# A change to a kernel

A Trainium2 kernel in raw Bass. Each change is traced through the code before it is run; then its result is given, and at the end why.

## The inputs

From the reference program:

~~~python
kernel_name = 'mk_gnn_preln_d4_gnn_r32_2ffb07'
~~~

The reference program's inputs, by name, type and shape:

~~~text
x: float32 [3125, 64]
src: int32 [103125]
dst: int32 [103125]
edge_type_16: int32 [103125]
edge_type_8: int32 [103125]
edge_weight1: float32 [103125, 1]
node_type_4: int32 [3125]
L0_gnn_weight: float32 [8, 64, 64]
L0_gnn_h_bias: float32 [64]
L0_gnn_loop_weight: float32 [64, 64]
L1_gnn_weight: float32 [16, 64, 64]
L2_gnn_weight1: float32 [64, 64]
L2_gnn_weight2: float32 [64, 64]
L3_gnn_Wk: float32 [4, 64, 64]
L3_gnn_Wq: float32 [4, 64, 64]
L3_gnn_Wv: float32 [4, 64, 64]
L3_gnn_Wa: float32 [4, 64, 64]
L3_gnn_rel_att: float32 [4, 8, 16, 16]
L3_gnn_rel_msg: float32 [4, 8, 16, 16]
L3_gnn_rel_pri: float32 [4, 8]
~~~

## The kernel

This version passes the check below. Parts that the changes do not touch are left out, as marked.

~~~python
from contextlib import ExitStack
import concourse.bass as bass
from concourse import mybir
P = 128
F32 = mybir.dt.float32
F16 = mybir.dt.float16
BF16 = mybir.dt.bfloat16
I32 = mybir.dt.int32
ALU = mybir.AluOpType
ACT = mybir.ActivationFunctionType
AX_X = mybir.AxisListType.X
N = 3125
E = 103125
D = 64
NW = -(-N // P)
NP = NW * P
NB = NW + 1
EC = -(-E // P)
CB = -(-NB // 7) * 7
LASTP = E - (P - 1) * EC
LASTN = N - (NW - 1) * P
T = 832
assert T >= EC + NW and T % 32 == 0 and EC // 32 * 32 < EC < EC // 32 * 32 + 32 and EC % 32 < 16
REC = 4
RB = 31
assert EC % (2 * RB) == 0
G = 16
MAXLOC = float(P)
FLAG = 2.0 ** 100
COLS = 2 * T
AW = 68
WPB = 7
ACC0 = 4
BANK = 512
SCRATCH = 17 * T
ACC_BANKS = -(-NW // WPB)
SW = -(-NW // 2)
AC = SW * P
DW = D + 1
WIDE = 8
WB = 4
PARTS = ((0, 7), (7, 13), (13, 19), (19, 25))
HALVES = ((0, 2 * WPB), (2 * WPB, NW))
RING = 64
TAIL = EC % 16
R0, R1, R3 = 8, 16, 8
NT = 4
H, HS = 4, 16
EPS = 1e-5
FAR = 1.0e30
def acc_at(w):
    return (w // WPB) * BANK + ACC0 + (w % WPB) * AW
class Steps:
    def __init__(self, engine, sem):
        self.engine, self.sem, self.done, self.at, self.per = engine, sem, 0, None, 0
    def after(self, instruction):
        self.then(instruction)
        self.wait()
    def then(self, instruction):
        instruction.then_inc(self.sem, 1)
        self.done += 1
    def wait(self, but=0):
        now = self.done - but if self.at is None else self.at * self.per + (self.done - but)
        self.engine.wait_ge(self.sem, now)
    def enter(self, index, per, first=0):
        self.at, self.per, self.entered = index, per, self.done
        self.done -= first * per
    def leave(self, turns, first=0):
        assert self.done + first * self.per - self.entered == self.per, (self.done, self.entered, self.per)
        self.at, self.done = None, self.entered + self.per * turns
class Group:
    def __init__(self, turn, half):
        self.turn, self.half, self.n = turn, half, turn * 2 + half
    def next(self):
        return Group(self.turn + self.half, 1 - self.half)
    def prev(self):
        return Group(self.turn - (1 - self.half), 1 - self.half)
    def second(self):
        return isinstance(self.n, int) and self.n == 1
def gnn_kernel(nc, x, src, dst, edge_type_16, edge_type_8, edge_weight1, node_type_4, w0, bias0,
               loop0, w1, w2a, w2b, wk, wq, wv, wa, rel_att, rel_msg, rel_pri, out):
    table0 = nc.dram_tensor("table0", [NP * R0, D], F32, kind="Internal").ap()
    table1 = nc.dram_tensor("table1", [NP * R1, D], F32, kind="Internal").ap()
    counts = nc.dram_tensor("counts", [2 * NW, P, AC], F32, kind="Internal").ap()
    table3 = nc.dram_tensor("table3", [NP * R3, 2 * D], F32, kind="Internal").ap()
    records = nc.dram_tensor("records", [T * P, REC], I32, kind="Internal").ap()
    resorted = nc.dram_tensor("resorted", [EC * P, REC], I32, kind="Internal").ap()
    squares = [nc.dram_tensor(f"square{i}", [P, P], F32, kind="Internal").ap() for i in range(2)]
    locals_t = nc.dram_tensor("locals_t", [T, P], BF16, kind="Internal").ap()
    sizes = nc.dram_tensor("sizes", [P, 1], F32, kind="Internal").ap()
    split_sums = nc.dram_tensor("split_sums", [NP + COLS, AW], F32, kind="Internal").ap()
    with ExitStack() as ctx:
        def sb(name, shape, dt=F32):
            return ctx.enter_context(nc.sbuf_tensor(name, shape, dt))
        def sem(name):
            return ctx.enter_context(nc.semaphore(name))
        acc = ctx.enter_context(nc.psum_tensor("acc", [P, ACC_BANKS * BANK], F32))
        work = ctx.enter_context(nc.psum_tensor("work", [P, 4 * BANK], F32))
        def bank(i):
            return work[:, i * BANK:(i + 1) * BANK]
        ident = sb("ident", [P, P])
        identb = sb("identb", [P, P], BF16)
        before = sb("before", [P, P])
# ... lines 104 to 133 left out
        def cut(n, dt=F32):
            a = scratch[:, spos[0]:spos[0] + n]
            spos[0] += n
            assert spos[0] <= SCRATCH
            return a.bitcast(dt) if dt != F32 else a
# ... lines 139 to 281 left out
        L = [Layer(n) for n in range(4)]
# ... lines 283 to 286 left out
        s_prod, s_own, s_ownT = sem("s_prod"), sem("s_own"), sem("s_ownT")
        s_gap, s_exp, s_exT, s_ex = sem("s_gap"), sem("s_exp"), sem("s_exT"), sem("s_ex")
        s_mask, s_inner, s_msg = sem("s_mask"), sem("s_inner"), sem("s_msg")
        s_sum, s_split = sem("s_sum"), sem("s_split")
        s_heads, s_runp, s_run, s_factor = sem("s_heads"), sem("s_runp"), sem("s_run"), sem("s_factor")
        s_ended, s_endp, s_endT = sem("s_ended"), sem("s_endp"), sem("s_endT")
        s_cleared, s_scattered, s_again = sem("s_cleared"), sem("s_scattered"), sem("s_again")
        HALF_T = T // 2
        ENDS = 3 * BANK + HALF_T
        W3 = 8 + 3 * H
        CHUNKS = QUADS = -(-NP // BANK)
        CHUNK = COLS // P
        RUNS = NP // P * AW
        TURNS = T // (2 * G)
# ... lines 301 to 313 left out
        def load_rows(sp, g):
            sp.dma_start(recs[:, bass.ds(g.n * G, G), :], records[bass.ds(g.n * (G * P), G * P), :].rearrange("(j p) r -> p j r", p=P)).then_inc(s_rows[g.half], 16)
        def store_table(sp, lay, table, width):
            rows = table.rearrange("(w p r) d -> w p (r d)", p=P, r=width // table.shape[1])
            for w in range(NW):
                sp.wait_ge(lay.taken[w % 2], w // 2 + 1)
                sp.dma_start(rows[w], piece(w, width)).then_inc(lay.stored[w % 4], 16)
                if lay is L[0] and w == 16:
                    sp.wait_ge(s_sorted, 1)
                    for h in range(2):
                        load_rows(sp, Group(0, h))
        def piece(w, width):
            if width == R0 * D:
                return evac[w % 2][:, w // 2 % 2 * width:(w // 2 % 2 + 1) * width]
            return (evac[0][:, :], evac[1][:, :], cs[:, :, :].rearrange("p w d -> p (w d)")[:, 0:width], scratch[:, SCRATCH - width:SCRATCH])[w % 4]
        def wait_stored(engine, lay):
            for i in range(4):
                engine.wait_ge(lay.stored[i], 16 * ((NW + 3 - i) // 4))
        def spread_sp(sp):
            for i in range(2):
                sp.wait_ge(s_located[i], 16 * ((T // G // 4 + 1 - i) // 2))
            sp.wait_ge(s_hm, CHUNKS)
            sp.dma_start(spread, locals_t[0:G, :].rearrange("g e -> (g e)").partition_broadcast(P)).then_inc(s_spread, 16)
            with sp.Fori(1, T // G) as n:
                sp.wait_ge(s_hotT, n)
                sp.sem_inc(sp_held, 1)
                sp.dma_start(spread, locals_t[bass.ds(n * G, G), :].rearrange("g e -> (g e)").partition_broadcast(P)).then_inc(s_spread, 16)
        def finish(sp):
            for g in range(NW // 8):
                sp.wait_ge(s_outx, g + 1)
                sp.dma_start(out[8 * g * P:8 * (g + 1) * P, :].rearrange("(w p) d -> p w d", p=P), xs[:, 8 * g:8 * g + 8, :]).then_inc(s_out, 16)
            sp.wait_ge(s_outx, NW // 8 + 1)
            sp.dma_start(out[(NW - 1) * P:N, :], xs[0:LASTN, NW - 1, :]).then_inc(s_out, 16)
            sp.wait_ge(s_out, 16 * (NW // 8 + 1))
        def load_group(sp, g):
            _, starts = nc.values_load_multi_w_load_instructions(
                start_i[0:1, bass.ds(g.n * G, G)], engines=[sp.engine], min_val=0, max_val=(T - 1) * P,
                skip_runtime_bounds_check_because="starts are sums of counts of edges")
            for k in range(G):
                sp.dma_start(item_recs[:, g.half * G + k, :], records[bass.ds(starts[k], P), :]).then_inc(s_recs[g.half], 16)
        def load_edges(sp, a, to, n, ahead):
            for rows in (slice(0, 7 * 16), slice(7 * 16, P - 1)):
                sp.dma_start(to[rows, :], a[rows.start * n + ahead:rows.stop * n + ahead].rearrange("(p c) -> p c", c=n)).then_inc(s_edges, 16)
            sp.dma_start(to[P - 1:P, 0:LASTP - ahead], a[(P - 1) * n + ahead:E].rearrange("(p c) -> p c", p=1)).then_inc(s_edges, 16)
        def late_weights(sp):
            sp.wait_ge(s_clear, 2)
# ... lines 360 to 374 left out
        def types(sp):
            sp.dma_start(types_i[:, 0:N], node_type_4.partition_broadcast(P)).then_inc(s_types, 16)
        def clear_sums(sp):
            for c in range(0, RUNS, 2 * P):
                n = min(2 * P, RUNS - c)
                sp.dma_start(split_sums[0:NP, :].rearrange("(p r) c -> p (r c)", p=P)[:, c:c + n], zeros[:, 0:2 * n].bitcast(F32)).then_inc(s_cleared, 16)
# ... lines 381 to 418 left out
        def counts_act(act, k):
# ... lines 420 to 423 left out
            for w in range(NW):
                to = keep[w % 2]
                _, (end,) = nc.values_load_multi_w_load_instructions(
                    ends[0:1, w:w + 1], engines=[act.engine], min_val=WIDE, max_val=T + WIDE,
                    skip_runtime_bounds_check_because="ends are counts of tiles, and WIDE")
                if w >= 2 or k > 0:
                    act.wait_ge(s_kept[w % 2], 16 * (w // 2 + k * ((NW + 1 - w % 2) // 2)))
# ... lines 431 to 438 left out
        def degrees_act(act, k, w):
            n_win = (SW, NW - SW)[k]
            for j in range(n_win):
                last = nc.scalar.activation(junk[:, :], keep[w % 2][:, j * P:(j + 1) * P], ACT.Copy, accum_out=degp[:, k * SW + j, w:w + 1])
                last.then_inc(s_degrees, 1)
                act.wait_ge(s_degrees, k * SW * NW + w * n_win + j + 1)
# ... lines 445 to 472 left out
        def quad_blocks(g):
            return range(max(0, 4 * g - 4), min(4 * g, T // G // 4))
        def flags_act(act, b):
            act.wait_ge(s_fourp, b + 1)
            if b >= 2:
                act.wait_ge(s_marked, b - 1)
                act.wait_ge(s_located[b % 2], 16 * (b // 2))
            nc.scalar.activation(evac[b % 2][0:D, 0:BANK // 2].bitcast(BF16), bank(2 + b % 2)[0:D, :], ACT.Copy, scale=FLAG).then_inc(s_fourT, 1)
            act.wait_ge(s_fourT, b + 1)
            act.dma_start(locals_t[b * 4 * G:(b + 1) * 4 * G, :].rearrange("(n j) e -> j n e", j=G),
                          evac[b % 2][0:D:H, 0:BANK // 2].bitcast(BF16).rearrange("q (n e) -> q n e", e=P)).then_inc(s_located[b % 2], 16)
# ... lines 484 to 498 left out
        def gather_group(pool, lay, table, q, many):
            for j in range(many):
                at = (q * G + j) * DW
                pool.indirect_dma_start(ring[:, at:at + D], None, table,
                                        bass.IndirectOffsetOnAxis(stage_row[q % 2][:, j:j + 1], 0)).then_inc(lay.gathered[q % 2], 16)
        def turn_pe(pe, turned, turned_sb, n_rows, source):
            for w in range(NW):
                if w % 4 == 0 and w >= 8:
                    pe.wait_ge(turned_sb, w // 4 - 1)
                if w == HALVES[1][0]:
                    pe.wait_ge(L[0].norm, 2)
                last = nc.tensor.transpose(bank((w // 4) % 2)[0:n_rows, (w % 4) * P:(w % 4 + 1) * P], source(w), ident[:, :])
                if w % 4 == 3 or w == NW - 1:
                    last.then_inc(turned, 1)
        def node_pe(pe, k):
# ... lines 514 to 533 left out
            pe.wait_ge(s_sizes, 1)
            nc.tensor.matmul(sizes_at(0, 1), falls[:, :], ones[:, 0:1], start=False, stop=False, skip_group_check=True).then_inc(s_tiles, 1)
            for w in range(NW):
                pe.wait_ge(lay.turned_sb, w // 4 + 1)
# ... lines 538 to 541 left out
                if w == NW - 1:
                    pe.wait_ge(s_sizes, 2)
                    nc.tensor.matmul(sizes_at(1, NB), totals[:, 0:NB], ones[:, 0:1], start=False, stop=False, skip_group_check=True).then_inc(s_tiles, 1)
                if w >= 2:
                    pe.wait_ge(lay.taken[w % 2], w // 2)
# ... lines 547 to 549 left out
                last.then_inc(lay.made, 1)
                last = nc.tensor.matmul(acc[:, acc_at(w):acc_at(w) + D], lhsT, loop_sb[:, :], start=False, stop=False, skip_group_check=True)
            last.then_inc(lay.summed, 1)
        def sizes_at(i, rows):
            b = ACC_BANKS - 1 if i == 0 else 0
            return acc[0:rows, b * BANK + ACC0 + WPB * AW + i:b * BANK + ACC0 + WPB * AW + i + 1]
        def clear_acc():
            for b in range(ACC_BANKS):
                nc.tensor.matmul(acc[:, b * BANK:(b + 1) * BANK], identb[:, :], zeros[:, :], start=True, stop=False, skip_group_check=True)
        def turn_pairs_pe(pe, lay):
            for p in range(SW):
                n = min(2, NW - 2 * p) * D
                if p % 4 == 0 and p >= 8:
                    pe.wait_ge(lay.turned_sb, p // 4 - 1)
                if p == HALVES[1][0] // 2:
                    pe.wait_ge(lay.norm, 2)
                last = nc.tensor.transpose(bank((p // 4) % 2)[0:n, (p % 4) * P:(p % 4 + 1) * P], hs[:, 2 * p:min(2 * p + 2, NW), :].rearrange("p w d -> p (w d)"), ident[:, :])
                if p % 4 == 3 or p == SW - 1:
                    last.then_inc(lay.turned, 1)
        def made(p, i):
            both = (work, acc)[p % 2]
            return both[:, i * 2 * BANK:(i + 1) * 2 * BANK]
# ... lines 572 to 587 left out
        def edge_pe(pe, k):
# ... lines 589 to 596 left out
            for b in range(4):
                last = nc.tensor.matmul(bank(b), identb[:, :], zeros[:, :], start=True, stop=False, skip_group_check=True)
            last.then_inc(lay.tile, WIDE)
            with pe.Fori(0, TURNS) as it:
                for h in range(2):
# ... lines 602 to 605 left out
                    for j in range(G):
# ... lines 607 to 611 left out
                        for s in range(n_win):
                            last = nc.tensor.matmul(bank(s // 4)[:, s % 4 * P:(s % 4 + 1) * P], wide[(h * G + j) % WIDE][:, s * P:(s + 1) * P], hotb[h][:, j, :],
                                                    start=False, stop=False, skip_group_check=True)
                        last.then_inc(lay.tile, 1)
                    _, slots = nc.values_load_multi_w_load_instructions(
# ... lines 617 to 620 left out
                    for j in range(G):
                        last = nc.tensor.matmul(acc[:, bass.ds(offs_[j], DW)], hot[h][:, j, :], ring[:, bass.ds(slots[j], DW)],
                                                start=False, stop=False, skip_group_check=True)
                    last.then_inc(lay.summed, 1)
            stop_acc(lay)
        def stop_acc(lay):
            for b in range(ACC_BANKS):
                last = nc.tensor.matmul(acc[:, b * BANK:b * BANK + 1], identb[:, :], zeros[:, 0:1], start=False, stop=True, skip_group_check=True)
            last.then_inc(lay.done, 1)
        flat_recs = recs[:, :, :].rearrange("p t r -> p (t r)").bitcast(F32)
# ... lines 631 to 633 left out
        def dense_pe(pe):
# ... lines 635 to 637 left out
            for m in range(4 * QUADS):
                g, i = m // 4, m % 4
                many = min(4, NW - 4 * g)
                pe.wait_ge(s_block[i], 16 * (g * 4 + many))
                if i == 0 and g >= 2:
                    pe.wait_ge(s_catT, g - 1)
                if m == 2:
# ... lines 645 to 655 left out
                if n == 1:
                    for p in range(SW):
                        n_rows = min(2, NW - 2 * p) * D
                        if p % 4 == 0 and p >= 8:
                            pe.wait_ge(s_hsT, p // 4 - 1)
                        last = nc.tensor.transpose(bank(p // 4 % 2)[0:n_rows, p % 4 * P:(p % 4 + 1) * P], hd[:, 2 * p:min(2 * p + 2, NW), :].rearrange("p w d -> p (w d)"), ident[:, :])
# ... lines 662 to 665 left out
                if n == 8:
                    edges_pe(pe)
                if i == 1 and g > 0:
                    combine_pe(pe, g - 1)
            combine_pe(pe, QUADS - 1)
        def ends_pe(pe):
            pe.wait_ge(s_keys, 1)
            for c in range(CHUNK):
                last = nc.tensor.matmul(bank(0)[:, c:c + 1], ends_f[:, c * P:(c + 1) * P], ident[:, 0:1], start=True, stop=True)
            last.then_inc(s_keyp, 1)
        def flag_blocks(n):
            return range(2 * n - 2, min(2 * n, T // G // 4)) if n > 0 else ()
        def flags_pe(pe, b):
            if b == 0:
                pe.wait_ge(s_four, 1)
            if b >= 2:
                pe.wait_ge(s_fourT, b - 1)
            for q in range(4):
                n = 4 * b + q
                last = nc.tensor.matmul(bank(2 + b % 2)[0:D, q * P:(q + 1) * P], four[:, n * G * H:(n + 1) * G * H], identb[:, :], start=True, stop=True)
            last.then_inc(s_fourp, 1)
        def edges_pe(pe):
            pe.wait_ge(s_fourT, T // G // 4)
            for i in range(2):
                for c in range(2):
                    last = nc.tensor.matmul(bank(2 * i + c)[:, 0:HALF_T], identb[:, i * (P - 1):i * (P - 1) + 1].broadcast_to([P, P]), four_col(c), start=True, stop=True)
            last.then_inc(s_edgep, 1)
        def four_col(c):
            return four.rearrange("p (t h) -> p t h", h=H)[:, c * HALF_T:(c + 1) * HALF_T, 0]
        def marks_dve(dve, steps):
            after = steps.after
            for i in range(2):
                dve.wait_ge(s_kept[i], 2 * 16 * ((NW + 1 - i) // 2))
            after(nc.vector.tensor_scalar(local[:, :], local[:, :], MAXLOC, -1.0, ALU.min, ALU.max))
            after(nc.vector.tensor_copy(four.rearrange("p (t h) -> p t h", h=H), local[:, :].unsqueeze(2).broadcast_to([P, T, H])))
            dve.sem_inc(s_four, 1)
            flags = breaks.rearrange("q (n e) -> q n e", e=P)
            nc.vector.memset(flags[:, :, 0:1], -FLAG)
        def flags_dve(dve, blocks):
            flags = breaks.rearrange("q (n e) -> q n e", e=P)
            for b in blocks:
                dve.wait_ge(s_fourT, b + 1)
                t = evac[b % 2][0:D, 0:BANK // 2].bitcast(BF16).rearrange("q (n e) -> q n e", e=P)
                nc.vector.tensor_tensor(flags[:, 4 * b:4 * b + 4, 1:P], t[:, :, 0:P - 1], t[:, :, 1:P], ALU.subtract).then_inc(s_marked, 1)
        def edges_dve(dve, steps):
            dve.wait_ge(s_edgep, 1)
            for c in range(2):
                cols = slice(c * HALF_T, (c + 1) * HALF_T)
                nc.vector.tensor_copy(first_b[:, cols], bank(c)[:, 0:HALF_T])
                steps.after(nc.vector.tensor_copy(last_b[:, cols], bank(2 + c)[:, 0:HALF_T]))
# ... lines 716 to 743 left out
        def rows_dve(dve, steps):
            dve.wait_ge(s_keyp, 1)
            steps.after(nc.vector.scalar_tensor_tensor(end_f[:, :], bank(0)[:, 0:CHUNK], 0.0, spare[:, :], ALU.is_equal, ALU.mult))
            steps.after(nc.vector.scalar_tensor_tensor(end_row[:, :], end_f[:, :], -1.0, bank(0)[:, 0:CHUNK], ALU.add, ALU.add))
        def combine_pe(pe, g):
            pe.wait_ge(s_catT, g + 1)
            if g > 0:
                pe.wait_ge(s_added, g)
            for w in range(4 * g, min(4 * g + 4, NW)):
                rows, cols = slice(w % 2 * D, (w % 2 + 1) * D), slice(w // 2 * P, (w // 2 + 1) * P)
                for n in range(2):
                    last = nc.tensor.matmul(combined(w)[:, w % 4 // 2 * D:(w % 4 // 2 + 1) * D], (sumT, hdT)[n][rows, cols], w2_sb[rows, n, :], start=(n == 0), stop=(n == 1))
            last.then_inc(s_comb, 1)
        def combined(w):
            return acc[:, (2 + w % 2) * BANK:(3 + w % 2) * BANK]
# ... lines 759 to 762 left out
            def wide(a):
                return a.unsqueeze(2).broadcast_to([P, n, D])
# ... lines 765 to 780 left out
            def wide(a):
                return a.unsqueeze(2).broadcast_to([P, n, D])
# ... lines 783 to 793 left out
        def table_dve(dve, steps, k):
            lay = L[k]
            if k == 0:
                return
            for g in range(-(-SW // 4)):
                n = min(4, SW - 4 * g) * P
                rows = P if 8 * g + 8 <= NW else D
                dve.wait_ge(lay.turned, g + 1)
                nc.vector.tensor_copy(hT[0:rows, g * 4 * P:g * 4 * P + n], bank(g % 2)[0:rows, 0:n]).then_inc(lay.turned_sb, 1)
            take_table(dve, lay, 0, (R0, R1)[k] * D)
        def take_table(engine, lay, parity, width, first=0, end=NW):
            for w in range(first, end):
                if w % 2 != parity and lay is not L[0]:
                    continue
                engine.wait_ge(lay.made, min(w - w % 2 + 2, NW) if lay is L[1] else w + 1)
# ... lines 809 to 832 left out
        def edge_dve(dve, steps, k):
# ... lines 834 to 854 left out
            def slots(g):
                half_ring = g.turn % 2 if isinstance(g.turn, int) else g.turn & 1
                return ring[:, bass.ds(half_ring * (2 * G * DW) + g.half * (G * DW), G * DW)].rearrange("p (g c) -> p g c", c=DW)[:, :, 0:D]
            def step(g, left=1, many=G):
                ts = bass.ds(g.n * G, G)
                nc.vector.tensor_scalar(srci[:, :], row16[:, ts], 4, None, ALU.arith_shift_right).then_inc(s_scal, 1)
                dve.wait_ge(s_scal, g.n * 2 + (first * 2 + 1))
                dve.sem_inc(dve_held, 1)
                nc.vector.tensor_scalar(stage_f[g.half][:, 0, :], srci[:, :], -float(k * AC), None, ALU.add).then_inc(s_scal, 1)
                dve.wait_ge(s_scal, g.n * 2 + (first * 2 + 2))
                dve.sem_inc(dve_held, 1)
                for b in range(G // WB):
                    few = slice(b * WB, b * WB + WB)
                    if b == G // WB // 2 and left:
                        stage(g.next(), many == G)
                    nc.vector.tensor_tensor(hotb[g.half][:, few, :], iotab[:, :].unsqueeze(1).broadcast_to([P, WB, P]),
                                            local[:, bass.ds(g.n * G + b * WB, WB)].unsqueeze(2).broadcast_to([P, WB, P]), ALU.is_equal).then_inc(s_hots, 1)
                    dve.wait_ge(lay.tile, g.n * G + b * WB + WB)
                    dve.sem_inc(dve_held, 1)
                    for j in range(b * WB, b * WB + WB):
                        last = nc.vector.tensor_scalar(wide[(g.half * G + j) % WIDE], iotas[:, :], stage_f[g.half][:, 0, j:j + 1], None, ALU.is_equal)
                    last.then_inc(s_wides, 1)
                    dve.wait_ge(s_hots, g.n * (G // WB) + (first * (G // WB) + b + 1))
                    dve.sem_inc(dve_held, 1)
                    last = nc.vector.tensor_copy(hot[g.half][:, few, :], hotb[g.half][:, few, :])
                if many == 0:
                    last.then_inc(s_weighed, 1)
                    return
                dve.wait_ge(lay.gathered[g.half], g.turn * (16 * G) + 16 * many)
                dve.sem_inc(dve_held, 1)
                weight = recs[:, ts, 2].bitcast(F32)
                nc.vector.tensor_tensor(slots(g), slots(g), weight.unsqueeze(2).broadcast_to([P, G, D]), ALU.mult).then_inc(s_weighed, 1)
# ... lines 887 to 891 left out
            step(Group(TURNS - 1, 0), many=TAIL)
            step(Group(TURNS - 1, 1), left=0, many=0)
            dve.wait_ge(lay.done, 1)
        def stage_rows(g, k):
            nc.vector.tensor_copy(stage_row[g.half][:, 0:G], recs[:, bass.ds(g.n * G, G), k]).then_inc(L[k].staged, 1)
# ... lines 897 to 930 left out
        def add2_dve(dve, steps, g):
            n = min(4, NW - 4 * g)
            ws = slice(4 * g, 4 * g + n)
            dve.wait_ge(s_comb, g + 1)
            for odd in range(min(2, n)):
                few = slice(4 * g + odd, 4 * g + n, 2)
                m = (n + 1 - odd) // 2
                steps.after(nc.vector.tensor_tensor(cs[:, few, :], combined(4 * g + odd)[:, 0:m * D].rearrange("p (w d) -> p w d", d=D),
                                                    hist[:, 1, few].unsqueeze(2).broadcast_to([P, m, D]), ALU.mult))
            steps.after(nc.vector.tensor_tensor(xs[:, ws, :], xs[:, ws, :], cs[:, ws, :], ALU.add))
            dve.sem_inc(s_added, 1)
            norm3_dve(dve, steps, g)
        def types_dve(dve, steps):
            dve.wait_ge(s_types, 16)
            steps.after(nc.vector.memset(types_i[:, N:NP], 0))
        def read_falls(engine):
            _, (value,) = nc.values_load_multi_w_load_instructions(
                falls_i[0:1, 0:1], engines=[engine.engine], min_val=0, max_val=EC * P,
                skip_runtime_bounds_check_because="it is a count of edges")
            return value
# ... lines 951 to 978 left out
        def turned_square(pool, to, of):
            for rows in (slice(0, P // 2), slice(P // 2, P)):
                pool.dma_start(to[rows, :], of[:, rows].rearrange("p b -> b p"), allow_slow_non_contiguous=True).then_inc(s_sortp, 16)
        def square(i):
            return work_sq[:, i * P:(i + 1) * P]
        def rel3_pe(pe):
            pe.wait_ge(s_weights3, 16 * (W3 + 6))
            for i in range(2):
                pe.wait_ge(L[1].taken[i], (NW + 1 - i) // 2)
            for r in range(R3):
                last = nc.tensor.transpose(bank(2)[0:D, r * D:(r + 1) * D], att[:, r, :], ident[0:D, 0:D])
            last.then_inc(s_attp, 1)
            pe.wait_ge(s_attT, 1)
            for r in range(R3):
                last = nc.tensor.matmul(bank(3)[0:D, r * D:(r + 1) * D], attT[:, r, :], attT[:, r, :], start=True, stop=True)
            last.then_inc(s_relp, 1)
            pe.wait_ge(s_rel, 1)
        def rel3_dve(dve, steps):
            dve.wait_ge(s_attp, 1)
            nc.vector.tensor_copy(attT[:, :, :].rearrange("p r d -> p (r d)"), bank(2)[0:D, :]).then_inc(s_attT, 1)
            dve.wait_ge(s_relp, 1)
            steps.after(nc.vector.scalar_tensor_tensor(rel3[0:D, :, 0:D], bank(3)[0:D, :].rearrange("p (r d) -> p r d", d=D), float(HS) ** -0.5,
                                                       pri[:, :].unsqueeze(2).broadcast_to([D, R3, D]), ALU.mult, ALU.mult))
            dve.sem_inc(s_rel, 1)
        def node3_pe(pe):
            lay = L[3]
            def turn(g):
                pe.wait_ge(lay.norm, g + 1)
                if g >= 2:
                    pe.wait_ge(lay.turned_sb, g - 1)
                for w in range(4 * g, min(4 * g + 4, NW)):
                    for i in range(2):
                        last = nc.tensor.matmul(bank(g % 2)[i * D:(i + 1) * D, w % 4 * P:(w % 4 + 1) * P], hs[:, w, :], ident[:, :], start=True, stop=True)
                last.then_inc(lay.turned, 1)
# ... lines 1013 to 1038 left out
        def typed_pe(pe, weights, in_psum, in_sbuf, first=0, end=NW):
            for w in range(first, end):
                if w % 8 == 0 and w >= 16:
                    pe.wait_ge(in_sbuf, w // 8 - 1)
                for j in range(2):
                    last = nc.tensor.matmul(bank(2 + w // 8 % 2)[:, (w % 8) * D:(w % 8 + 1) * D], hm[j][:, w * P:(w + 1) * P], weights[:, j, :], start=(j == 0), stop=(j == 1))
                if w % 8 == 7 or w == NW - 1:
                    last.then_inc(in_psum, 1)
        def turned_act(act, signals, g):
            cols = slice(g * BANK, min(g * BANK + BANK, NP))
            act.wait_ge(signals[0], g + 1)
            nc.scalar.activation(hT2[:, cols], bank(g % 2)[:, 0:cols.stop - cols.start], ACT.Copy).then_inc(signals[1], 1)
        def masked_dve(dve, n, g):
            cols = slice(g * BANK, min(g * BANK + BANK, NP))
            dve.wait_ge(turned3[n - 1][1], g + 1)
            for j in range(2):
                last = nc.vector.scalar_tensor_tensor(hm[j][:, cols], types_i[:, cols], half[:, j:j + 1], hT2[:, cols], ALU.is_equal, ALU.mult)
            last.then_inc(s_hm, 1)
# ... lines 1057 to 1059 left out
        def stage3(g):
            nc.vector.tensor_copy(stage_row[g.half][:, 0:G], row8[:, bass.ds(g.n * G, G)]).then_inc(L[3].staged, 1)
# ... lines 1062 to 1075 left out
                n = min(8, NW - 8 * g) * D
                dve.wait_ge(s_qp, g + 1)
                cols = slice(g * 8 * D, g * 8 * D + n)
                rest = geq[:, 0:n]
                after(nc.vector.tensor_copy(q_parts[:, 0, cols], bank(2 + g % 2)[:, 0:n]))
                after(nc.vector.tensor_tensor(rest, bank(2 + g % 2)[:, 0:n], q_parts[:, 0, cols], ALU.subtract))
                dve.sem_inc(s_qn, 1)
                after(nc.vector.tensor_copy(q_parts[:, 1, cols], rest))
                after(nc.vector.tensor_tensor(rest, rest, q_parts[:, 1, cols], ALU.subtract))
                after(nc.vector.tensor_copy(q_parts[:, 2, cols], rest))
            rows_dve(dve, steps)
        def attend_dve(dve, steps):
            lay = L[3]
            def few(b):
                return slice(b * WB, b * WB + WB)
            def front(g):
                dve.wait_ge(s_spread, 16 * (g.n + 1))
                dve.sem_inc(dve_held, 1)
                nc.vector.tensor_scalar(hotT.rearrange("p g e -> p (g e)"), spread, part_flag[:, 0:1], None, ALU.is_equal).then_inc(s_hotT, 1)
            def separate(g, first=False):
                ts = bass.ds(g.n * G, G)
                if not first and not g.second():
                    dve.wait_ge(s_sum, g.n - 1)
                    dve.sem_inc(dve_held, 1)
                nc.vector.tensor_tensor(mark[g.half][:, :, 0], local[:, ts], first_b[:, ts], ALU.is_equal).then_inc(s_mask, 1)
                nc.vector.tensor_tensor(mark[g.half][:, :, 1], local[:, ts], last_b[:, ts], ALU.is_equal).then_inc(s_mask, 1)
                dve.wait_ge(s_mask, g.n * 4 + 2)
                dve.sem_inc(dve_held, 1)
                nc.vector.tensor_tensor(masked[g.half][:, :], mark[g.half][:, :, 0], mark[g.half][:, :, 1], ALU.add).then_inc(s_mask, 1)
                dve.wait_ge(s_mask, g.n * 4 + 3)
                dve.sem_inc(dve_held, 1)
                nc.vector.scalar_tensor_tensor(masked[g.half][:, :], masked[g.half][:, :], 1000.0, local[:, ts], ALU.mult, ALU.add).then_inc(s_mask, 1)
                dve.wait_ge(s_mask, g.n * 4 + 4)
                dve.sem_inc(dve_held, 1)
                for b in range(G // WB):
                    last = nc.vector.tensor_tensor(inner[g.half][:, few(b), :], iota[:, 0:P].unsqueeze(1).broadcast_to([P, WB, P]),
                                                   masked[g.half][:, few(b)].unsqueeze(2).broadcast_to([P, WB, P]), ALU.is_equal)
                last.then_inc(s_inner, 1)
            def step(g, first=False, left=2):
                at = bass.ds(g.n * P, P)
                dve.wait_ge(s_picked, g.n + 1)
                dve.sem_inc(dve_held, 1)
                if left > 0:
                    front(g.next())
                dve.wait_ge(lay.gathered[g.half], (g.turn + 1) * (16 * G))
                dve.sem_inc(dve_held, 1)
                nc.vector.tensor_tensor(prod, rows3[g.half][:, :, 0:D], work[:, BANK:3 * BANK].rearrange("p (g d) -> p g d", d=D), ALU.mult).then_inc(s_prod, 1)
                nc.vector.tensor_copy(falls_at[0:D, :], breaks[:, at])
                dve.wait_ge(s_prod, g.n + 1)
                dve.sem_inc(dve_held, 1)
                nc.vector.tensor_reduce(own, prod.rearrange("p g (h d) -> p (g h) d", d=HS), AX_X, ALU.add).then_inc(s_own, 1)
                dve.wait_ge(s_ownT, g.n + 1)
                dve.sem_inc(dve_held, 1)
                steps.then(nc.vector.tensor_tensor_scan(top[0:D, :], falls_at[0:D, :], bank(3)[0:D, 0:P], -FLAG, ALU.add, ALU.max))
                steps.wait()
                dve.sem_inc(dve_held, 1)
                steps.then(nc.vector.tensor_tensor_scan(top[0:D, P - 2::-1], falls_at[0:D, P - 1:0:-1], top[0:D, P - 2::-1], top[0:D, P - 1:P], ALU.add, ALU.max))
                steps.wait()
                dve.sem_inc(dve_held, 1)
                nc.vector.tensor_tensor(gap[0:D, :], bank(3)[0:D, 0:P], top[0:D, :], ALU.subtract).then_inc(s_gap, 1)
                last = nc.vector.tensor_copy(edge_max[:, bass.ds(g.n, 1), :].rearrange("q o c -> q (o c)"), top[0:D, 0:P:P - 1])
                if left == 0:
                    last.then_inc(s_heads, 1)
                separate(g, first)
                dve.wait_ge(s_ex, g.n + 1)
                dve.sem_inc(dve_held, 1)
                nc.vector.tensor_tensor(msg[g.half][:, :, 0:D].rearrange("p g (h d) -> p g h d", d=HS), rows3[g.half][:, :, D:2 * D].rearrange("p g (h d) -> p g h d", d=HS),
                                        msg[g.half][:, :, D:AW].unsqueeze(3).broadcast_to([P, G, H, HS]), ALU.mult).then_inc(s_msg, 1)
                if left > 1:
                    dve.wait_ge(s_msg, g.n + 1)
                    dve.sem_inc(dve_held, 1)
                    stage3(g.next().next())
            front(Group(0, 0))
            for h in range(2):
                cols = (slice(0, D), slice(D, AW))[h]
                o = heads[0:D, :, cols]
                i = ident[0:D, 0:D].rearrange("q (j h) -> q j h", h=H)
                if h == 0:
                    o = o.rearrange("q j (h d) -> q j h d", d=HS)
                    i = i.unsqueeze(3).broadcast_to([D, G, H, HS])
                steps.after(nc.vector.tensor_copy(o, i))
            pipeline(dve, step, steps, 4)
            steps.wait()
        def attend_pe(pe):
            for b in range(ACC_BANKS):
                nc.tensor.matmul(acc[:, b * BANK:(b + 1) * BANK], identb[:, :], zeros[:, :], start=True, stop=False, skip_group_check=True)
            def pick(g, first=False):
                _, offsets = nc.values_load_multi_w_load_instructions(
                    q_off[0:1, bass.ds(g.n * G, G)], engines=[pe.engine], min_val=0, max_val=(NW - 1) * D,
                    skip_runtime_bounds_check_because="tiles' windows are below NW")
                pe.wait_ge(s_hotT, g.n + 1)
                pe.sem_inc(pe_held, 1)
                if not first:
                    pe.wait_ge(s_prod, g.n)
                    pe.sem_inc(pe_held, 1)
                for j in range(G):
                    for i in range(3):
                        last = nc.tensor.matmul(work[:, BANK + j * D:BANK + (j + 1) * D], hotT[:, j, :], q_parts[:, i, bass.ds(offsets[j], D)], start=(i == 0), stop=(i == 2))
                last.then_inc(s_picked, 1)
            def step(g, first=False, left=2):
                pe.wait_ge(s_own, g.n + 1)
                pe.sem_inc(pe_held, 1)
                if not first and not g.second():
                    pe.wait_ge(s_split, g.n - 1)
                    pe.sem_inc(pe_held, 1)
                if g.second():
                    pe.wait_ge(s_ex, 1)
                nc.tensor.transpose(bank(3)[0:D, 0:P], own, ident[:, :]).then_inc(s_ownT, 1)
                if left > 0:
                    pick(g.next())
                pe.wait_ge(s_exp, g.n + 1)
                pe.sem_inc(pe_held, 1)
                nc.tensor.transpose(bank(3)[:, 0:D], ex[0:D, :], ident[0:D, 0:D]).then_inc(s_exT, 1)
                if left == 0:
                    spread_max(0, 3 * 4)
                if not first:
                    add(g.prev())
                if left == 0:
                    pe.wait_ge(s_heads, 2)
                    spread_max(3 * 4, G)
            def spread_max(first, end):
                pe.wait_ge(s_heads, 1)
                for j in range(first, end):
                    last = nc.tensor.matmul(bank(j // 4 % 3)[0:AW, j % 4 * (2 * T // G):(j % 4 + 1) * (2 * T // G)], heads[0:D, j, :], edge_max[:, :, :].rearrange("q n c -> q (n c)"), start=True, stop=True)
                last.then_inc(s_runp, 1)
            def add(g, last=False):
                _, offsets = nc.values_load_multi_w_load_instructions(
                    acc_off[0:1, bass.ds(g.n * G, G)], engines=[pe.engine], min_val=acc_at(0), max_val=acc_at(NW - 1),
                    skip_runtime_bounds_check_because="tiles' windows are below NW")
                pe.wait_ge(s_inner, g.n + 1)
                pe.sem_inc(pe_held, 1)
                pe.wait_ge(s_msg, g.n + 1)
                pe.sem_inc(pe_held, 1)
                for j in range(G):
                    nc.tensor.matmul(acc[:, bass.ds(offsets[j], AW)], inner[g.half][:, j, :], msg[g.half][:, j, :], start=False, stop=False, skip_group_check=True)
                if last:
                    pe.wait_ge(s_split, T // G - 1)
                else:
                    pe.wait_ge(s_ex, g.n + 2)
                    pe.sem_inc(pe_held, 1)
                for j in range(G):
                    last = nc.tensor.matmul(bank(3)[0:AW, 2 * j:2 * j + 2], msg[g.half][:, j, :], mark[g.half][:, j, :], start=True, stop=True)
                last.then_inc(s_sum, 1)
            pe.wait_ge(s_qn, -(-NW // 8))
            pick(Group(0, 0), True)
            pipeline(pe, step)
            add(Group(TURNS - 1, 1), True)
            for b in range(ACC_BANKS):
                last = nc.tensor.matmul(acc[:, b * BANK:b * BANK + 1], identb[:, :], zeros[:, 0:1], start=False, stop=True, skip_group_check=True)
            last.then_inc(L[3].done, 1)
        def attend_act(act):
            def step(g, first=False, left=2):
                act.wait_ge(s_gap, g.n + 1)
                act.sem_inc(act_held, 1)
                nc.scalar.activation(ex[0:D, :], gap[0:D, :], ACT.Exp).then_inc(s_exp, 1)
                act.wait_ge(s_exT, g.n + 1)
                act.sem_inc(act_held, 1)
                nc.scalar.activation(msg[g.half][:, :, D:AW], bank(3)[:, 0:D].rearrange("p (g h) -> p g h", h=H), ACT.Copy).then_inc(s_ex, 1)
                if not first:
                    keep_split(g.prev())
            def keep_split(g):
                act.wait_ge(s_sum, g.n + 1)
                act.sem_inc(act_held, 1)
                nc.scalar.activation(split[0:AW, bass.ds(g.n * (2 * G), 2 * G)], bank(3)[0:AW, 0:2 * G], ACT.Copy).then_inc(s_split, 1)
            pipeline(act, step)
        def attend_last(act):
            act.wait_ge(s_sum, T // G)
            nc.scalar.activation(split[0:AW, COLS - 2 * G:COLS], bank(3)[0:AW, 0:2 * G], ACT.Copy).then_inc(s_split, 1)
        def attend_pool(pool):
            lay = L[3]
            wait_stored(pool, lay)
            with pool.Fori(0, TURNS) as it:
                for h in range(2):
                    pool.wait_ge(lay.staged, it * 2 + (h + 1))
                    pool.sem_inc(pool_held, 1)
                    for j in range(G):
                        pool.indirect_dma_start(rows3[h][:, j, :], None, table3,
                                                bass.IndirectOffsetOnAxis(stage_row[h][:, j:j + 1], 0)).then_inc(lay.gathered[h], 16)
            pool.wait_ge(s_cleared, 16 * -(-RUNS // (2 * P)))
            for c in range(CHUNK):
                pool.wait_ge(s_endT, 1 + (c >= 7))
                pool.indirect_dma_start(split_sums, bass.IndirectOffsetOnAxis(end_row[:, c:c + 1], 0), ended[:, c, :], None).then_inc(s_scattered, 16)
            pool.wait_ge(s_scattered, 16 * CHUNK)
            pool.dma_start(again, split_sums[0:NP, :].rearrange("(w p) c -> p w c", p=P)).then_inc(s_again, 16)
        def join_pe(pe):
            pe.wait_ge(s_split, T // G)
            pe.wait_ge(s_ended, 1)
            for c in range(CHUNK):
                last = nc.tensor.transpose(bank(c // 7)[:, c % 7 * AW:(c % 7 + 1) * AW], run[0:AW, c * P:(c + 1) * P], ident[0:AW, 0:AW])
                if c % 7 == 6 or c == CHUNK - 1:
                    last.then_inc(s_endp, 1)
        def join_act(act):
            attend_last(act)
            act.wait_ge(s_run, 1)
            nc.scalar.activation(run_max[0:AW, :], run_max[0:AW, :], ACT.Exp).then_inc(s_factor, 1)
        def join_dve(dve, steps):
            after = steps.after
            order = run_max[0:AW, :].rearrange("q (n j c) -> q n j c", j=G, c=2)
            for b in range(4):
                if b % 3 == 0:
                    dve.wait_ge(s_runp, b // 3 + 1)
                last = nc.vector.tensor_copy(order[:, :, 4 * b:4 * b + 4, :], bank(b % 3)[0:AW, 0:8 * (T // G)].rearrange("q (j n c) -> q n j c", j=4, c=2))
                if b == 2:
                    last.then_inc(s_heads, 1)
            after(last)
            after(nc.vector.tensor_tensor_scan(run[0:AW, :], run_breaks[0:AW, :], run_max[0:AW, :], -FLAG, ALU.add, ALU.max))
            after(nc.vector.tensor_tensor_scan(run[0:AW, COLS - 2::-1], run_breaks[0:AW, COLS - 1:0:-1], run[0:AW, COLS - 2::-1], run[0:AW, COLS - 1:COLS], ALU.add, ALU.max))
            after(nc.vector.tensor_tensor(run_max[0:AW, :], run_max[0:AW, :], run[0:AW, :], ALU.subtract))
            dve.sem_inc(s_run, 1)
            dve.wait_ge(s_factor, 1)
            dve.wait_ge(s_split, T // G)
            after(nc.vector.tensor_tensor(split[0:AW, :], split[0:AW, :], run_max[0:AW, :], ALU.mult))
            after(nc.vector.tensor_tensor_scan(run[0:AW, :], joined[0:AW, 0:COLS], split[0:AW, :], 0.0, ALU.mult, ALU.add))
            dve.sem_inc(s_ended, 1)
            for i in range(2):
                dve.wait_ge(s_endp, i + 1)
                n = min(7, CHUNK - 7 * i)
                nc.vector.tensor_copy(ended[:, 7 * i:7 * i + n, :], bank(i)[:, 0:n * AW].rearrange("p (k c) -> p k c", c=AW)).then_inc(s_endT, 1)
        def shares(dve, g):
            ws = slice(4 * g, min(4 * g + 4, NW))
            n = ws.stop - ws.start
            for i in range(2):
                last = nc.vector.tensor_tensor(twice[:, ws, i * D:(i + 1) * D].rearrange("p w (h d) -> p w h d", d=HS), again[:, ws, 0:D].rearrange("p w (h d) -> p w h d", d=HS),
                                               den[:, ws, :].unsqueeze(3).broadcast_to([P, n, H, HS]), ALU.mult)
            last.then_inc(s_twice2, 1)
        def output3_dve(dve, steps):
            after = steps.after
            dve.wait_ge(L[3].done, 1)
            dve.wait_ge(s_again, 16)
            for b in range(ACC_BANKS):
                n = min(WPB, NW - WPB * b)
                ws = slice(WPB * b, WPB * b + n)
                a = acc[:, b * BANK + ACC0:b * BANK + ACC0 + n * AW].rearrange("p (w c) -> p w c", c=AW)
                after(nc.vector.tensor_tensor(again[:, ws, :], again[:, ws, :], a, ALU.add))
            after(nc.vector.tensor_scalar(den[:, :, :], again[:, :, D:AW], 1.0e-30, None, ALU.max))
            after(nc.vector.reciprocal(den[:, :, :], den[:, :, :]))
            shares(dve, 0)
            for g in range(CHUNKS):
                if g + 1 < CHUNKS:
                    shares(dve, g + 1)
                masked_dve(dve, 2, g)
                if g == 4:
                    add_out(dve, 0)
            for g in range(1, -(-NW // 8)):
                add_out(dve, g)
        def add_out(dve, g):
            n = min(8, NW - 8 * g)
            dve.wait_ge(s_outp, g + 1)
            nc.vector.tensor_tensor(xs[:, 8 * g:8 * g + n, :], xs[:, 8 * g:8 * g + n, :], bank(2 + g % 2)[:, 0:n * D].rearrange("p (w d) -> p w d", d=D), ALU.add).then_inc(s_outx, 1)
        def output3_pe(pe):
            turned, turned_sb = turned3[1]
            for g in range(CHUNKS + 1):
                if g < CHUNKS:
                    pe.wait_ge(s_twice2, g + 1)
                    if g >= 2:
                        pe.wait_ge(turned_sb, g - 1)
                    for w in range(4 * g, min(4 * g + 4, NW)):
                        last = nc.tensor.transpose(bank(g % 2)[:, (w % 4) * P:(w % 4 + 1) * P], twice[:, w, :], ident[:, :])
                    last.then_inc(turned, 1)
# ... lines 1335 to 1337 left out
        def pipeline(engine, step, steps=None, per=0):
# ... lines 1339 to 1341 left out
            with engine.Fori(1, turns - 1) as it:
# ... lines 1343 to 1346 left out
                if steps:
                    steps.leave(turns - 2, 1)
            step(Group(turns - 1, 0), left=1)
            step(Group(turns - 1, 1), left=0)
        @block.sync
        def _(sp):
# ... lines 1353 to 1425 left out
        def _(pe):
            pe.wait_ge(s_const, 1)
            node_pe(pe, 0)
            pe.wait_ge(s_sizes, 3)
            nc.tensor.matmul(sizes_at(2, NB), before[0:NB, 0:NB], small[0:NB, 0:1], start=False, stop=False, skip_group_check=True).then_inc(s_tiles, 1)
            pe.wait_ge(s_sizes, 4)
            nc.tensor.matmul(sizes_at(3, NB), before[0:NB, 0:NB], small[0:NB, 1:2], start=False, stop=False, skip_group_check=True).then_inc(s_tiles, 1)
            pe.wait_ge(s_sizes, 5)
            for i in range(2):
# ... lines 1435 to 1616 left out
_INS = ['x', 'src', 'dst', 'edge_type_16', 'edge_type_8', 'edge_weight1', 'node_type_4', 'L0_gnn_weight',
        'L0_gnn_h_bias', 'L0_gnn_loop_weight', 'L1_gnn_weight', 'L2_gnn_weight1', 'L2_gnn_weight2',
        'L3_gnn_Wk', 'L3_gnn_Wq', 'L3_gnn_Wv', 'L3_gnn_Wa', 'L3_gnn_rel_att', 'L3_gnn_rel_msg', 'L3_gnn_rel_pri']
def kernel(**inputs):
# ... lines 1621 to 1623 left out
    from concourse.bass_utils import run_bass_kernel_spmd as _run
    nc = _bacc.Bacc("TRN2", target_bir_lowering=False, num_devices=1)
    arrays, args = {}, []
    for name in _INS:
        a = _np.ascontiguousarray(inputs[name])
        arrays[f"in_{name}_dram"] = a
        args.append(nc.dram_tensor(f"in_{name}_dram", a.shape, _mybir.dt.from_np(a.dtype), kind="ExternalInput").ap())
    out = nc.dram_tensor("out_0_dram", (N, D), _mybir.dt.from_np(_np.dtype("float32")), kind="ExternalOutput").ap()
# ... lines 1632 to 1635 left out
~~~

## The check

Each version is built for the chip and then run in the instruction-level simulator with its race detector on. The run must end, and the outputs must be finite and agree with the reference within bounds. A version can fail by a data race, a semaphore race, a deadlock, NaN or inf, wrong values, a read of memory that it has not written, or a refusal by the build. The simulator fills memory that was never written with NaN and refuses most reads of bytes that still belong to an earlier tile.

## Change 1, to the kernel above

~~~diff
--- before.py
+++ after.py
@@ -1173,10 +1173,12 @@
                         last = nc.tensor.matmul(work[:, BANK + j * D:BANK + (j + 1) * D], hotT[:, j, :], q_parts[:, i, bass.ds(offsets[j], D)], start=(i == 0), stop=(i == 2))
                 last.then_inc(s_picked, 1)
             def step(g, first=False, left=2):
+                if left == 0:
+                    add(g.prev(), ahead=True)
                 pe.wait_ge(s_own, g.n + 1)
                 pe.sem_inc(pe_held, 1)
                 if not first and not g.second():
-                    pe.wait_ge(s_split, g.n - 1)
+                    pe.wait_ge(s_split, g.n - (left > 0))
                     pe.sem_inc(pe_held, 1)
                 if g.second():
                     pe.wait_ge(s_ex, 1)
@@ -1186,11 +1188,10 @@
                 pe.wait_ge(s_exp, g.n + 1)
                 pe.sem_inc(pe_held, 1)
                 nc.tensor.transpose(bank(3)[:, 0:D], ex[0:D, :], ident[0:D, 0:D]).then_inc(s_exT, 1)
+                if not first and left > 0:
+                    add(g.prev())
                 if left == 0:
                     spread_max(0, 3 * 4)
-                if not first:
-                    add(g.prev())
-                if left == 0:
                     pe.wait_ge(s_heads, 2)
                     spread_max(3 * 4, G)
             def spread_max(first, end):
@@ -1198,7 +1199,7 @@
                 for j in range(first, end):
                     last = nc.tensor.matmul(bank(j // 4 % 3)[0:AW, j % 4 * (2 * T // G):(j % 4 + 1) * (2 * T // G)], heads[0:D, j, :], edge_max[:, :, :].rearrange("q n c -> q (n c)"), start=True, stop=True)
                 last.then_inc(s_runp, 1)
-            def add(g, last=False):
+            def add(g, last=False, ahead=False):
                 _, offsets = nc.values_load_multi_w_load_instructions(
                     acc_off[0:1, bass.ds(g.n * G, G)], engines=[pe.engine], min_val=acc_at(0), max_val=acc_at(NW - 1),
                     skip_runtime_bounds_check_because="tiles' windows are below NW")
@@ -1211,8 +1212,10 @@
                 if last:
                     pe.wait_ge(s_split, T // G - 1)
                 else:
-                    pe.wait_ge(s_ex, g.n + 2)
+                    pe.wait_ge(s_ex, g.n + 2 - ahead)
                     pe.sem_inc(pe_held, 1)
+                if ahead:
+                    pe.wait_ge(s_split, g.n)
                 for j in range(G):
                     last = nc.tensor.matmul(bank(3)[0:AW, 2 * j:2 * j + 2], msg[g.half][:, j, :], mark[g.half][:, j, :], start=True, stop=True)
                 last.then_inc(s_sum, 1)
@@ -1225,13 +1228,15 @@
             last.then_inc(L[3].done, 1)
         def attend_act(act):
             def step(g, first=False, left=2):
+                if left == 0:
+                    keep_split(g.prev())
                 act.wait_ge(s_gap, g.n + 1)
                 act.sem_inc(act_held, 1)
                 nc.scalar.activation(ex[0:D, :], gap[0:D, :], ACT.Exp).then_inc(s_exp, 1)
                 act.wait_ge(s_exT, g.n + 1)
                 act.sem_inc(act_held, 1)
                 nc.scalar.activation(msg[g.half][:, :, D:AW], bank(3)[:, 0:D].rearrange("p (g h) -> p g h", h=H), ACT.Copy).then_inc(s_ex, 1)
-                if not first:
+                if not first and left > 0:
                     keep_split(g.prev())
             def keep_split(g):
                 act.wait_ge(s_sum, g.n + 1)
~~~

### Trace

1. The hunks, in order.
 - PE `step`: with `left == 0`, `add(g.prev(), ahead=True)` runs first. The `s_split` wait becomes `g.n - (left > 0)`. It touches `acc`, work bank 3 and `s_sum`.
 - PE `step` tail: `add(g.prev())` only with `left > 0`. The last step runs `spread_max(0, 12)`, the `s_heads` wait and `spread_max(12, 16)` with nothing between (work banks 0 to 2).
 - `add` signature: `ahead=False`.
 - `add` body: wait `s_ex >= g.n + 2 - ahead`, and for `ahead` also `s_split >= g.n`.
 - ACT `step`: with `left == 0`, `keep_split(g.prev())` comes first; otherwise it stays at the end.

2. Numbers: T = 832, G = 16, TURNS = 26, groups 0 to 51. `pipeline` is partly left out, but prints `step(Group(turns - 1, 0), left=1)` for n = 50 and `step(Group(turns - 1, 1), left=0)` for n = 51. Only n = 51 takes new paths. For the others `left > 0` is True, so the wait is `g.n - 1`, and `add` waits `g.n + 2 - False`, both unchanged in value. Python's True and False act as 1 and 0 in this arithmetic; in the loop `g.n` is an expression, and the operand is still an integer subclass. No printed line rejects it.

3. Does the early `add(50)` deadlock? State after step 50:
 - PE: own transpose 50, `pick(51)`, exT = 51, then `add(49)`, which waits `s_ex >= 51` and brings `s_sum` to 50.
 - ACT: `s_ex` = 51, then `keep_split(49)` waits `s_sum >= 50` and brings `s_split` to 50.
 - DVE: `separate(50)` waits `s_sum >= 49` and gives `s_inner` = 51; then `s_ex >= 51`, and `s_msg` = 51. With `left=1`, `stage3` is skipped.
 PE `add(50, ahead)` needs `s_inner >= 51`, `s_msg >= 51`, `s_ex >= 51`, `s_split >= 50`. All four come from step 50 work that needs nothing later from PE. It then signals `s_sum` = 51.

4. Last step onward. ACT `keep_split(50)` waits `s_sum >= 51`, copies columns 1600 to 1631 of `split`, and makes `s_split` = 51. PE waits `s_own >= 52`: DVE needs `s_picked` = 52, from `pick(51)` in PE step 50, and that pick's `s_hotT >= 52` comes from `front(51)` in DVE step 50. PE waits `s_split >= 51`, met only through ACT's moved copy, which now precedes ACT's `s_gap >= 52` wait. The transpose gives `s_ownT` = 52, DVE gives `s_gap` = 52, ACT `s_exp` = 52, PE `s_exT` = 52, ACT `s_ex` = 52, DVE `s_msg` = 52. The chain is acyclic. The moved copy and the raised wait belong together, and both are present.

5. Bank 3 before the sums of 50: who may still use it? Three earlier readers exist. DVE's scans and `gap` for 50 finished before `s_gap` = 51, hence before `s_exp` = 51, which PE awaited. ACT's read of the ex transpose 50 is covered by `s_ex >= 51`. ACT's read of sums 49 is covered by the added `s_split >= 50`. Without that added line the sums could overwrite a live read; with it every reader is finished.

6. Bank 3 after the sums of 50. The own transpose 51 writes `[0:D, 0:P]`, overlapping `[0:AW, 0:32]`; ACT's read of those sums ends at `s_split` = 51, awaited. The ex transpose 51 then follows `s_exp >= 52`, after DVE's reads through `s_gap`. PE writes follow issue order, as the Trainium skill's PSUM page states for matmuls, and all are `start=True`, so none adds to what an earlier one left.

7. `add(51, last)` waits `s_split >= T // G - 1` = 51. Formerly 51 came after ACT's copy of ex 51; now it comes before. Can the sums of 51 overwrite the ex transpose while ACT reads it? `add` first has `pe.wait_ge(s_msg, g.n + 1)` = 52, and DVE's message multiply follows `dve.wait_ge(s_ex, g.n + 1)` = 52, signalled by that very ACT copy. So `s_ex` = 52 orders the read before `s_msg` = 52 and before these matmuls. The dropped cover is replaced by an existing chain. ACT's read of sums 50 is covered by `s_split` = 51.

8. SBUF buffers. `msg[0]`, `inner[0]` and `mark[0]` hold group 50 when the early add reads them. Next writes are to half 1: `separate(51)` writes `mark[1]`, `masked[1]`, `inner[1]` after `s_sum >= 50`, so `add(49)` is complete. ACT writes `msg[1]` after exT = 52, later than `add(49)` on PE. `ex` is rewritten after `s_gap` = 52, which lies behind own transpose 51 and so behind ex transpose 50. No read of group 50's half is overtaken.

9. `spread_max`. Its first part waits `s_heads >= 1` and writes banks 0 to 2. DVE's product read of banks 1 and 2 for 51 ended before `s_own` = 52. It signals `s_runp` = 1. The `s_heads >= 2` wait needs `join_dve`'s copy of b = 2, hence the end of DVE step 51: that needs `s_ex` = 52 and `s_sum >= 50`, both available without `add(51)`. The calls of `attend_dve` and `join_dve` are left out; formerly PE also waited here before `add(51)`, and the only work removed from ahead of the wait, `add(50)`, has already run earlier. The second part writes bank 0 after DVE's in-order copies b = 0 to 2, and gives `s_runp` = 2.

10. Closing counts. `add(51)` brings `s_sum` to 52; `attend_last` waits 52 and makes `s_split` 52, as `join_dve` and `join_pe` want. Each of `s_sum` and `s_split` still has one producing engine and one increment per group. `pe_held` and `act_held` increments per step are unchanged in number; the new immediate `s_split` wait has none, like the one in the `last` branch. `acc` still receives groups 49, 50, 51 in order, so sums are the same.

11. Weighing: no cycle, unordered access or changed value appeared. The riskiest new access is the sums of 51 into bank 3 after ACT's ex read, closed by `pe.wait_ge(s_msg, g.n + 1)` behind `dve.wait_ge(s_ex, g.n + 1)`. A small remainder lies in the hidden block code and the boolean in an expression. The forecast is a pass.

Verdict before the run: it passes the check (chance of passing: 90 in 100).

### Result

The version passed the check.

## Why change 1 passed

A near version failed with a data race:

~~~text
PsumBankConflict: PSUM bank conflict (core 0): PE WRITE(work) and the earlier Activation READ(work) both use PSUM bank 7, partitions 0-31, and nothing orders them: the earlier instruction is Activation instruction #1048 and engine PE is only synchronized with Activation instructions through #1047.
Prior Instruction I-3160 : ACT Activation out=[dt.float32@recs_set+1568:[[3328, 68], [1, 32]]] in=[dt.float32@work_set+1536:[[2048, 68], [1, 32]], 0, 1, 0] func=ActivationFunctionType.Copy  update:S[s_split]++1
[cut]
~~~

From that version to this one:

~~~diff
--- before.py
+++ after.py
@@ -1215,4 +1215,6 @@
                     pe.wait_ge(s_ex, g.n + 2 - ahead)
                     pe.sem_inc(pe_held, 1)
+                if ahead:
+                    pe.wait_ge(s_split, g.n)
                 for j in range(G):
                     last = nc.tensor.matmul(bank(3)[0:AW, 2 * j:2 * j + 2], msg[g.half][:, j, :], mark[g.half][:, j, :], start=True, stop=True)
~~~

The weak spot is work bank 3. In the last step PE runs `add(g.prev(), ahead=True)`, so the sums of group 50 go to `bank(3)[0:AW, ...]` before PE reaches its own `s_split` wait. The wait `pe.wait_ge(s_ex, g.n + 2 - ahead)` asks only for 51, which ACT's copy into `msg` for group 50 gives. ACT issues `keep_split(49)` after that copy, and it still reads bank 3.

The added `pe.wait_ge(s_split, g.n)` asks for 50, which `keep_split(49)` signals. The near version lacks only this wait and its `if ahead:` guard. Its message fits: the ACT read writes column 1568 = 49 * 32, starts at `work` column 1536 = 3 * 512 and updates `s_split`. It is instruction #1048, while PE was synchronized only through #1047, likely the `s_ex` copy just before. Bank 7 is work bank 3 behind four `acc` banks.

Later uses are ordered too. The raised wait `g.n - (left > 0)` = 51 covers ACT's read of sums 50, and the moved `keep_split` supplies that count before ACT waits on `s_gap`. For the last sums, `s_msg` = 52 stands behind `s_ex` = 52.

The deciding rule comes from the message and the Trainium skill's PSUM page: two engines' accesses to one bank and quadrant must be ordered by a semaphore.

The trace in hindsight. The forecast was right. Step 5 decided it: it listed the three earlier readers of bank 3 and tied the read of sums 49 to the added `s_split >= 50`, the very read the near version's message names. Steps 3 and 4 recount correctly, with `s_sum` 50 then 51, `s_split` 50 then 51, and columns 1600 to 1631. Step 7 rightly replaced the lost cover of ex 51 by the `s_ex` to `s_msg` chain. Step 2 rested on printed calls of the partly left-out `pipeline`, and step 9 noted the unprinted calls of `attend_dve` and `join_dve`; the pass settles both doubts for the simulator. The chip was not run.

To carry over. When a PE write into a shared PSUM bank is moved ahead of the wait that used to precede it, list every earlier reader of that bank and match each to a semaphore count signalled by that read itself or by a later compute instruction of its engine, not by the same engine's preceding instruction.
